# A change to a kernel

A Trainium2 kernel in Tile for eight cores. Each change is traced through the code before it is run; then its result is given, and at the end why.

## The inputs

From the reference program:

~~~python
kernel_name = 'mk_xattn_ffn_d1_seqx_r4_7722c1'
~~~

The reference program's inputs, by name, type and shape, before any split over the cores:

~~~text
x: bfloat16 [32, 128, 256]
ctx_512: bfloat16 [32, 128, 128]
L0_xattn_Wq: bfloat16 [256, 256]
L0_xattn_bq: bfloat16 [256]
L0_xattn_Wk: bfloat16 [128, 256]
L0_xattn_bk: bfloat16 [256]
L0_xattn_Wv: bfloat16 [128, 256]
L0_xattn_bv: bfloat16 [256]
L0_xattn_Wo: bfloat16 [256, 256]
L0_xattn_bo: bfloat16 [256]
L0_ffn_router_w: bfloat16 [256, 8]
L0_ffn_router_b: bfloat16 [8]
L0_ffn_routed_w1: bfloat16 [8, 256, 128]
L0_ffn_routed_w3: bfloat16 [8, 256, 128]
L0_ffn_routed_w2: bfloat16 [8, 128, 256]
L0_ffn_shared_w1: bfloat16 [2, 256, 128]
L0_ffn_shared_w3: bfloat16 [2, 256, 128]
L0_ffn_shared_w2: bfloat16 [2, 128, 256]
~~~

## The kernel

This version passes the check below.

~~~python
import concourse.bass as bass
import concourse.tile as tile
from concourse import mybir
from concourse.libnrt import PhysicalAddress, get_dma_mask_from_physical, logical_to_physical_core_id
from concourse.masks import make_identity
class Plan:
    def __init__(self):
        self.t = {}
    def key(self, name):
        return name if isinstance(name, str) else ".".join(str(x) for p in name for x in (p if isinstance(p, tuple) else (p,)))
    def add(self, name, fn):
        self.t[self.key(name)] = fn
    def fn(self, name):
        return self.t.get(self.key(name))
ORDER = """
st1.0 wu.0 st1.1 ctt ag1.1 ag1.0 wu.2 ctv wu.1 ep1.0 st1.2 pw1.0 kp.1 ag1.2 st1.3 kp.0 bqf ln1.1 bkp ln1.0
kv.1.0 ag1.3 lt.0 ep1.1 kv.0.0 pw1.1 kv.1.1 xv.0 vp.0 vp.1 ln1.3 ln1.2 lq.0.0 kv.0.1 lq.0.1 qv.0.0 qv.0.1 xb.2
lt.1 sc.0.0 xv.1 xb.1 vv.1 ex.0.0 sc.0.2 xb.0 ex.0.1 vv.0 lq.1.0 ex.0.3 xb.3 sc.1.0 qv.1.0 ex.0.2 sc.1.2
ex.1.0 lq.1.1 av.0.0 ex.1.2 qv.1.1 av.0.2 ex.1.3 sc.3.2 rc.0 ex.1.1 om.0 sc.2.0 ex.3.2 sc.2.2 ex.2.1 ot.0
ex.2.0 av.1.0 ov.0 ex.2.3 sc.3.0 ex.2.2 av.1.2 ex.3.0 rd.0 rc.1 ex.3.1 wo.0 om.1 ex.3.3 ot.1 st2.0 av.3.0 tbl
ov.1 av.3.2 ag2.0 ep2.0 rd.1 pw2.0 rc.3 wo.1 na.0 av.2.0 st2.1 av.2.2 ag2.1 nt.0 ep2.1 pw2.1 nv.0 rc.2 up.0.8
na.1 om.2 nt.1 om.3 si.0.8 ot.2 nv.1 ot.3 ov.2 rl.0 mu.0.8 ov.3 wo.2 lg.0 mx.0 wo.3 st2.2 d.0 up.0.1 th.0
ag2.2 mi.0 gt.0 oh.0 ep2.2 st2.3 om2.0 up.0.0 si.0.1 gp.0 ag2.3 pw2.2 ep2.3 mu.0.1 gtr.0 pw2.3 si.0.0 na.2
up.0.3 gTv.0 na.3 gw.0 nt.2 mu.0.0 si.0.3 nt.3 nv.2 dn.0.8 mu.0.3 nv.3 up.2.1 ck0 rl.2 ck1 up.1.3 si.2.1 lg.2
mx.2 up.1.0 si.1.3 mi.2 d.2 up.1.8 oh.2 th.2 si.1.0 mu.1.3 gbe.0 gt.2 up.0.2 si.1.8 mu.1.0 om2.2 ckm up.1.1
si.0.2 mu.1.8 gp.2 gtr.2 mu.2.1 dn.1.8 mu.0.2 gTv.2 up.2.8 si.1.1 ckv gw.2 up.3.3 mu.1.1 si.2.8 up.1.2 mu.2.8
si.3.3 up.2.2 mu.3.3 si.1.2 up.2.3 mu.1.2 si.2.2 sg.1.3 up.2.0 sg.1.1 si.2.3 sg.0.0 dn.1.1 sg.0.2 gbe.2 si.2.0
sg.0.3 dn.0.2 sg.1.2 mu.2.3 dn.0.3 dn.1.2 mu.2.2 dn.1.3 sg.1.0 mu.2.0 dn.1.0 sg.0.1 dn.0.0 rc0.1.0 dn.0.1
dn.2.8 up.3.2 rc0.0.0 up.3.8 si.3.2 up.3.0 si.3.8 sg.2.0 guard sg.2.1 dn.2.0 si.3.0 send.0 sg.2.2 dn.2.1
sg.2.3 mu.3.2 dn.2.3 up.3.1 sg.3.2 mu.3.8 mu.3.0 si.3.1 dn.3.8 dn.3.2 sg.3.0 sg.3.3 dn.2.2 mu.3.1 dn.3.3
rc0.2.0 dn.3.0 sg.3.1 dn.3.1 send.1 rc0.3.128 rc0.3.0 send.2
"""
NCORE = 8
F32 = mybir.dt.float32
BF = mybir.dt.bfloat16
FP = mybir.dt.float16
U32 = mybir.dt.uint32
I32 = mybir.dt.int32
ACT = mybir.ActivationFunctionType
ALU = mybir.AluOpType
ET = mybir.EngineType
NH = 16
DK = 16
EPS = 1e-5
MODE = ("AAAAA", "AAAAA", "AAAAA", "AAAAA")
OV_A = (3,)
NA_A = ()
NV_A = (3,)
def input_shard_spec():
    rows = (("core_a", "core_b", "hbm"), None, None)
    return {"x": rows, "ctx_512": rows}
def kernel(tc: tile.TileContext, ins: dict, outs: list) -> None:
    nc = tc.nc
    out = outs[0]
    x_d, ctx_d = ins["x"], ins["ctx_512"]
    V, S, G, T, SP = nc.vector, nc.scalar, nc.gpsimd, nc.tensor, nc.sync
    with (
        tc.sbuf_pool(name="const", bufs=1) as cp,
        tc.sbuf_pool(name="work", bufs=1) as wk,
        tc.sbuf_pool(name="ring", bufs=4) as rg,
        tc.tile_pool(name="dram", bufs=1, space=bass.MemoryType.DRAM) as dp,
        tc.tile_pool(name="ps_s", bufs=6, space=bass.MemoryType.PSUM) as ps_s,
        tc.tile_pool(name="ps_a", bufs=1, space=bass.MemoryType.PSUM) as ps_a,
    ):
        xs = cp.tile([128, 4, 256], BF, name="xs")
        cs = cp.tile([128, 4, 128], BF, name="cs")
        wq = cp.tile([128, 2, 256], BF, name="wq")
        wkk = cp.tile([128, 256], BF, name="wkk")
        wv = cp.tile([128, 256], BF, name="wv")
        wo = cp.tile([128, 2, 256], BF, name="wo")
        rw = cp.tile([128, 2, 8], BF, name="rw")
        w1 = cp.tile([128, 10, 2, 128], BF, name="w1")
        w3 = cp.tile([128, 10, 2, 128], BF, name="w3")
        w2 = cp.tile([128, 10, 256], BF, name="w2")
        rb = cp.tile([128, 8], BF, name="rb")
        bqk = cp.tile([128, 2, 2], BF, name="bqk")
        bqf = cp.tile([128, 2, 2], F32, name="bqf")
        bvo = cp.tile([128, 2, 256], BF, name="bvo")
        xb = cp.tile([128, 4, 256], FP, name="xb")
        lands = [cp.tile([128, NCORE, n, 256], BF, name="land%d" % i) for i, n in enumerate((2, 1, 1))]
        res = cp.tile([128, 4, 256], BF, name="res")
        idb = cp.tile([128, 128], BF, name="idb")
        idf = cp.tile([128, 128], FP, name="idf")
        ones = cp.tile([128, 128], BF, name="ones")
        vaug = cp.tile([128, 4, NH, DK + 1], FP, name="vaug")
        mhalf = cp.tile([128, 4], F32, name="mhalf")
        ckt = [cp.tile([128, 4 * NH], (F32, BF)[i], name="ckt%d" % i) for i in range(2)]
        low = cp.tile([1, 1], I32, name="low")
        slows = {n: cp.tile([128, 2, 128], BF, name="slow" + n) for n in ("s", "h", "hg", "m", "mg")}
        smx = cp.tile([128, 4], F32, name="smx")
        snm = cp.tile([128, 4], F32, name="snm")
        sE = cp.tile([128, 4, 128], BF, name="sE")
        iot = cp.tile([128, 8], U32, name="iot")
        par = cp.tile([128, 2], F32, name="par")
        bkp = cp.tile([128, 2], F32, name="bkp")
        pi = cp.tile([128, 1], I32, name="pi")
        pj = cp.tile([128, 1], I32, name="pj")
        actd = cp.tile([128, 2], F32, name="actd")
        ctT = wk.tile([128, 4, 128], BF, name="ctT")
        ke = [wk.tile([128, 2, 512], FP, name="ke%d" % p) for p in range(2)]
        qT = wk.tile([128, 4, 2, 128], FP, name="qT")
        rza = wk.tile([128, 4, NH], F32, name="rza")
        xn2T = wk.tile([128, 2, 512], FP, name="xn2T")
        gb = wk.tile([128, 8, 512], FP, name="gb")
        acc2 = [ps_a.tile([128, 2, 256], F32, name="acc%d" % i) for i in range(2)]
        acc = [acc2[b % 2][:, b // 2, :] for b in range(4)]
        xr = x_d.rearrange("b p d -> p b d")
        def wview(n):
            return ins[n].rearrange("e (p k) h -> p e k h", k=2)
        ALL = {ET.PE, ET.Activation, ET.DVE, ET.Pool, ET.SP}
        def front():
            SP.dma_start(out=xs[:, 0:2, :], in_=xr[:, 0:2, :])
            S.dma_start(out=cs[:], in_=ctx_d.rearrange("b p d -> (b p) d").rearrange("(p j) d -> p j d", j=4))
            V.memset(ones[:, 0:128], 1.0)
            make_identity(nc, idb[:])
            V.memset(rb[:].bitcast(F32), 0.0)
            SP.dma_start(out=xs[:, 2:4, :], in_=xr[:, 2:4, :])
            S.dma_start(out=wkk[:], in_=ins["L0_xattn_Wk"][:, :])
            SP.dma_start(out=wq[:], in_=ins["L0_xattn_Wq"].rearrange("(p k) n -> p k n", k=2))
            with nc.allow_non_contiguous_dma(reason="biases, one element per partition"):
                for i, n in enumerate(("bq", "bk")):
                    S.dma_start(out=bqk[:, i, :], in_=ins["L0_xattn_" + n].rearrange("(m p) -> p m", p=128))
            SP.dma_start(out=wv[:], in_=ins["L0_xattn_Wv"][:, :])
            SP.dma_start(out=bvo[:, 0, :], in_=ins["L0_xattn_bv"][:].unsqueeze(0).to_broadcast([128, 256]))
            SP.dma_start(out=bvo[:, 1, :], in_=ins["L0_xattn_bo"][:].unsqueeze(0).to_broadcast([128, 256]))
            SP.dma_start(out=wo[:], in_=ins["L0_xattn_Wo"].rearrange("(p k) n -> p k n", k=2))
            SP.dma_start(out=rb[0:1, :], in_=ins["L0_ffn_router_b"][:].unsqueeze(0))
            SP.dma_start(out=rw[:], in_=ins["L0_ffn_router_w"].rearrange("(p k) e -> p k e", k=2))
            SP.dma_start(out=w1[:, 8:10], in_=wview("L0_ffn_shared_w1"))
            SP.dma_start(out=w3[:, 8:10], in_=wview("L0_ffn_shared_w3"))
            SP.dma_start(out=w2[:, 8:10], in_=ins["L0_ffn_shared_w2"].rearrange("e p d -> p e d"))
            SP.dma_start(out=w1[:, 0:8], in_=wview("L0_ffn_routed_w1"))
            SP.dma_start(out=w3[:, 0:8], in_=wview("L0_ffn_routed_w3"))
            SP.dma_start(out=w2[:, 0:8], in_=ins["L0_ffn_routed_w2"].rearrange("e p d -> p e d"))
            S.activation(actd[:], ones[:, 0:2], ACT.Exp, scale=0.0)
            wm = ps_s.tile([128, 512], F32, name="wm", tag="s")
            for _ in range(5):
                T.matmul(wm[:], lhsT=ones[:, 0:128], rhs=ones[:, 0:1].to_broadcast([128, 512]), start=True, stop=True)
            V.memset(mhalf[:], -0.5)
            V.memset(vaug[:, :, :, DK:DK + 1], 1.0)
            G.iota(pi[:], pattern=[[1, 1]], base=0, channel_multiplier=1)
            V.tensor_scalar(pj[:], pi[:], 4, 1, op0=ALU.logical_shift_right, op1=ALU.bitwise_and)
            G.iota(iot[:], pattern=[[1, 8]], base=0, channel_multiplier=0, allow_small_or_imprecise_dtypes=True)
            V.tensor_copy(idf[:], idb[:])
            V.tensor_copy(par[:, 1:2], pj[:])
            V.tensor_scalar(par[:, 0:1], par[:, 1:2], -1.0, 1.0, op0=ALU.mult, op1=ALU.add)
        P = Plan()
        D = {}
        slow = {}
        def ps(tag, key, shape, dt=F32):
            if slow:
                n = shape[1] if len(shape) == 2 else shape[1] * shape[2] if len(shape) == 3 else shape[1] * shape[2] * shape[3]
                v = slow["ps"][0:shape[0], :]
                v = (v if dt == F32 else v.bitcast(dt))[:, 0:n]
                if len(shape) == 3:
                    v = v.rearrange("p (a b) -> p a b", b=shape[2])
                if len(shape) == 4:
                    v = v.rearrange("p (a b c) -> p a b c", b=shape[2], c=shape[3])
                D[key] = v
                return v
            D[key] = ps_s.tile(shape, dt, name=key[0] if isinstance(key, tuple) else key, tag=tag)
            return D[key]
        def ring(name, bufs):
            return slow[name] if slow else rg.tile([128, 2, 128], BF, name=name, bufs=bufs)
        def add(name, eng, dur, deps, fn, **kw):
            P.add(name, fn)
        C = 0.0008
        mv1 = [wk.tile([128, 2, 2], F32, name="mv1%d" % h) for h in range(2)]
        ve1 = [wk.tile([128, 2], F32, name="ve1%d" % h) for h in range(2)]
        rs1 = [wk.tile([128, 2], F32, name="rs1%d" % h) for h in range(2)]
        xn1 = [wk.tile([128, 2, 256], FP, name="xn1%d" % h) for h in range(2)]
        xT1 = [wk.tile([128, 2, 256], FP, name="xT1%d" % h) for h in range(2)]
        st1 = [wk.tile([128, 6], F32, name="st1%d" % b) for b in range(4)]
        def t_ln1(h):
            mv, ve, rs, xn, xT = mv1[h], ve1[h], rs1[h], xn1[h], xT1[h]
            for j in range(2):
                b = 2 * h + j
                add(("st1", b), "V", 0.335, [], lambda b=b: V.bn_stats(st1[b][:], xs[:, b, :]), ready=(2.47, 3.5)[h])
                add(("ag1", b), "V", 0.075, [("st1", b)], lambda b=b, j=j: V.bn_aggr(mv[:, j, :], st1[b][:]))
            add(("ep1", h), "V", 0.07, [("ag1", 2 * h), ("ag1", 2 * h + 1)], lambda: V.tensor_scalar(ve[:], mv[:, :, 1], EPS, None, op0=ALU.add))
            add(("pw1", h), "G", 0.664, [("ep1", h)], lambda: G.tensor_tensor(rs[:], ve[:], mhalf[:, 0:2], op=ALU.pow))
            for j in range(2):
                b = 2 * h + j
                e = "G" if b == 3 else "V"
                add(("ln1", b), e, 1.19 if e == "G" else 0.256, [("pw1", h)], lambda b=b, j=j, e=e: (G if e == "G" else V).tensor_scalar(
                    xn[:, j, :], xs[:, b, :], mv[:, j, 0:1], rs[:, j:j + 1], op0=ALU.subtract, op1=ALU.mult))
            def lt():
                px = ps("s", ("px", h), [128, 2, 2, 128], FP)
                for k in range(2):
                    for j in range(2):
                        T.transpose(px[:, k, j, :], xn[:, j, k::2], idf[:])
            add(("lt", h), "P", 512 * C, [("ln1", 2 * h), ("ln1", 2 * h + 1)], lt, alloc=[("s", ("px", h))])
            add(("xv", h), "V", 0.331, [("lt", h)], lambda: V.tensor_copy(xT[:], D["px", h][:].rearrange("p k j t -> p k (j t)")), uses=[("px", h)])
            for m in range(2):
                tag = "s"
                def lq(m=m, tag=tag):
                    pq = ps(tag, ("pq", h, m), [128, 2, 128])
                    for k in range(2):
                        T.matmul(pq[:], lhsT=wq[:, k, m * 128:(m + 1) * 128], rhs=xT[:, k, :], start=k == 0, stop=k == 1)
                e = "A" if h == 0 else "V"
                add(("lq", h, m), "P", 768 * C, [("xv", h)], lq, alloc=[(tag, ("pq", h, m))])
                add(("qv", h, m), e, 0.36 if e == "A" else 0.39, [("lq", h, m), "bqf"],
                    lambda m=m, e=e: addp(S if e == "A" else V, qT[:, 2 * h:2 * h + 2, m, :], D["pq", h, m][:], bqf[:, 0, m:m + 1]), uses=[("pq", h, m)])
        def addp(eng, dst, src, b):
            if eng is S:
                S.activation(dst, src, ACT.Identity, bias=b)
            else:
                eng.tensor_scalar(dst, src, b, None, op0=ALU.add)
        def cpy(eng, dst, src):
            if eng is S:
                S.copy(dst, src)
            else:
                eng.tensor_copy(dst, src)
        for i in range(3):
            def wu(i=i):
                w = ps("s", ("wu", i), [128, 512])
                T.matmul(w[:], lhsT=ones[:, 0:128], rhs=ones[:, 0:1].to_broadcast([128, 512]), start=True, stop=True)
            add(("wu", i), "P", 0.427, [], wu, alloc=[("s", ("wu", i))], bonus=-100.0 - i)
        add("bqf", "G", 0.12, [], lambda: G.tensor_copy(bqf[:], bqk[:]), ready=5.0, bonus=30.0)
        add("bkp", "G", 0.12, ["bqf"], lambda: G.tensor_scalar(bkp[:], par[:], bqf[:, 1, 1:2], None, op0=ALU.mult), bonus=30.0)
        def ctt():
            pt = ps("s", "pt", [128, 4, 128], BF)
            for j in range(4):
                T.transpose(pt[:, j, :], cs[:, j, :], idb[:])
        add("ctt", "P", 512 * C, [], ctt, alloc=[("s", "pt")], ready=3.0)
        add("ctv", "V", 0.331, ["ctt"], lambda: V.tensor_copy(
            ctT[:].rearrange("d b (j q) -> d b j q", j=4), D["pt"][:].rearrange("d j (b q) -> d b j q", b=4)), uses=["pt"])
        for m in range(2):
            def kp(m=m):
                pk = ps("s", ("pk", m), [128, 512])
                T.matmul(pk[:], lhsT=wkk[:, m * 128:(m + 1) * 128], rhs=ctT[:].rearrange("p b t -> p (b t)"), start=True, stop=True)
            def kv(m, c0, c1):
                for p in range(2):
                    if m == 0:
                        V.tensor_scalar(ke[p][:, m, c0:c1], D["pk", m][:, c0:c1], bqf[:, 1, m:m + 1], par[:, p:p + 1], op0=ALU.add, op1=ALU.mult)
                    else:
                        S.activation(ke[p][:, m, c0:c1], D["pk", m][:, c0:c1], ACT.Identity, bias=bkp[:, p:p + 1], scale=par[:, p:p + 1])
            add(("kp", m), "P", 0.6, ["ctv"], kp, alloc=[("s", ("pk", m))])
            e = "VA"[m]
            add(("kv", m, 0), e, (0.64, 0.69)[m], [("kp", m), "bqf" if m == 0 else "bkp"], lambda m=m, kv=kv: kv(m, 0, 128), uses=[("pk", m)], bonus=20.0)
            add(("kv", m, 1), e, (1.17, 1.12)[m], [("kp", m), "bqf" if m == 0 else "bkp"], lambda m=m, kv=kv: kv(m, 128, 512), uses=[("pk", m)])
        t_ln1(0)
        t_ln1(1)
        for h in range(2):
            tag = "s"
            def vp(h=h, tag=tag):
                pv = ps(tag, ("pv", h), [128, 2, 256])
                for j in range(2):
                    T.matmul(pv[:, j, :], lhsT=ctT[:, 2 * h + j, :], rhs=wv[:], start=True, stop=True)
            add(("vp", h), "P", 1024 * C * 0.7, ["ctv"], vp, alloc=[(tag, ("pv", h))], ready=6.5)
            add(("vv", h), "V", 0.6, [("vp", h)], lambda h=h: V.tensor_tensor(
                vaug[:, 2 * h:2 * h + 2, :, 0:DK], D["pv", h][:].rearrange("p b (h d) -> p b h d", d=DK),
                bvo[:, 0, :].rearrange("p (h d) -> p h d", d=DK).unsqueeze(1).to_broadcast([128, 2, NH, DK]), op=ALU.add), uses=[("pv", h)])
        ET_ = {}
        for b in range(4):
            add(("xb", b), "G", 0.62, [], lambda b=b: G.tensor_tensor(xb[:, b, :], xs[:, b, :], bvo[:, 1, :], op=ALU.add), ready=6.0)
        for h in range(2):
            add(("rd", h), "P", 0.3, [("xb", h), ("xb", h + 2)], lambda h=h: T.matmul(
                acc2[h][:], lhsT=idf[:], rhs=xb[:, h::2, :], start=True, stop=False, skip_group_check=True), banks=[h])
        on_ = [wk.tile([128, NH, DK], FP, name="on%d" % b) for b in range(4)]
        oT_ = [wk.tile([128, 2, 128], FP, name="oT%d" % b) for b in range(4)]
        st2 = [wk.tile([128, 6], F32, name="st2%d" % b) for b in range(4)]
        mv2 = [wk.tile([128, 2], F32, name="mv2%d" % b) for b in range(4)]
        ve2 = [wk.tile([128, 1], F32, name="ve2%d" % b) for b in range(4)]
        rs2 = [wk.tile([128, 1], F32, name="rs2%d" % b) for b in range(4)]
        xn2 = [wk.tile([128, 256], FP, name="xn2%d" % b) for b in range(4)]
        et_ = [[wk.tile([128, 2, 2, 128], BF, name="et%d%d" % (b, g)) for g in range(4)] for b in range(4)]
        def t_att(b):
            h = b // 2
            for g0 in (0, 2):
                def sc(g0=g0):
                    pss = [ps("s", ("sc", b, g0 + i), [128, 2, 2, 128]) for i in range(2)]
                    for m in range(2):
                        for p in range(2):
                            for i in range(2):
                                r = slice(32 * (g0 + i), 32 * (g0 + i) + 32)
                                T.matmul(pss[i][:, m, p, :], lhsT=ke[p][r, m, b * 128:(b + 1) * 128], rhs=qT[r, b, m, :], start=True, stop=True, skip_group_check=True)
                add(("sc", b, g0), "P", 0.4, [("kv", 0, min(b, 1)), ("kv", 1, min(b, 1)), ("qv", h, 0), ("qv", h, 1)], sc,
                    alloc=[("s", ("sc", b, g0 + i)) for i in range(2)], bonus=20.0 - 2 * b)
                for g in (g0, g0 + 1):
                    add(("ex", b, g), "A", 0.478, [("sc", b, g0)], lambda g=g: S.activation(et_[b][g][:], D["sc", b, g][:], ACT.Exp, scale=0.25),
                        uses=[("sc", b, g)], bonus=30.0 - 4 * b - g)
                def av(g0=g0):
                    if g0 == 0:
                        ps("s", ("po", b), [128, NH, DK + 1])
                    for g in (g0, g0 + 1):
                        for m in range(2):
                            for p in range(2):
                                hd = m * 8 + 2 * g + p
                                T.matmul(D["po", b][:, hd, :], lhsT=et_[b][g][:, m, p, :], rhs=vaug[:, b, hd, :], start=True, stop=True, skip_group_check=True)
                add(("av", b, g0), "P", 0.35, [("ex", b, g0), ("ex", b, g0 + 1), ("vv", h), ("av", b, 0) if g0 else None], av,
                    alloc=[("s", ("po", b))] if g0 == 0 else [], uses=[("po", b)] if g0 else [])
            add(("rc", b), "V", 0.165, [("av", b, 2)], lambda: V.reciprocal(rza[:, b, :], D["po", b][:, :, DK]), uses=[("po", b)])
            add(("om", b), "V", 0.335, [("rc", b)], lambda: V.tensor_tensor(
                on_[b][:], D["po", b][:, :, 0:DK], rza[:, b, :].unsqueeze(2).to_broadcast([128, NH, DK]), op=ALU.mult), uses=[("po", b)])
            def tr(key, src):
                p = ps("s", key, [128, 2, 128], FP)
                for k in range(2):
                    T.transpose(p[:, k, :], src[:, k::2], idf[:])
            add(("ot", b), "P", 256 * C, [("om", b)], lambda: tr(("pot", b), on_[b][:].rearrange("p h d -> p (h d)")), alloc=[("s", ("pot", b))])
            e, d = ("A", 0.264) if b in OV_A else ("V", 0.198)
            add(("ov", b), e, d, [("ot", b)], lambda e=e: cpy(S if e == "A" else V, oT_[b][:], D["pot", b][:]), uses=[("pot", b)])
            def wout():
                for k in range(2):
                    T.matmul(acc[b], lhsT=oT_[b][:, k, :], rhs=wo[:, k, :], start=False, stop=k == 1, skip_group_check=True)
            bk = [b % 2]
            add(("wo", b), "P", 512 * C, [("ov", b), ("rd", b % 2)], wout, banks=bk)
            add(("st2", b), "V", 0.335, [("wo", b)], lambda: V.bn_stats(st2[b][:], acc[b]), banks=bk)
            add(("ag2", b), "V", 0.075, [("st2", b)], lambda: V.bn_aggr(mv2[b][:], st2[b][:]))
            add(("ep2", b), "V", 0.07, [("ag2", b)], lambda: V.tensor_scalar(ve2[b][:], mv2[b][:, 1:2], EPS, None, op0=ALU.add))
            add(("pw2", b), "G", 0.505, [("ep2", b)], lambda: G.tensor_tensor(rs2[b][:], ve2[b][:], mhalf[:, 0:1], op=ALU.pow))
            if b in NA_A:
                add(("nm", b), "V", 0.08, [("pw2", b)], lambda: V.scalar_tensor_tensor(
                    ve2[b][:], mv2[b][:, 0:1], -1.0, rs2[b][:], op0=ALU.mult, op1=ALU.mult))
                add(("na", b), "A", 0.36, [("nm", b)], lambda: S.activation(
                    xn2[b][:], acc[b], ACT.Identity, bias=ve2[b][:, 0:1], scale=rs2[b][:, 0:1]), banks=bk)
            else:
                add(("na", b), "V", 0.452, [("pw2", b)], lambda: V.tensor_scalar(
                    xn2[b][:], acc[b], mv2[b][:, 0:1], rs2[b][:, 0:1], op0=ALU.subtract, op1=ALU.mult), banks=bk)
            e, d = ("A", 0.264) if b in NV_A else ("V", 0.198)
            add(("nt", b), "P", 256 * C, [("na", b)], lambda: tr(("px2", b), xn2[b]), alloc=[("s", ("px2", b))])
            add(("nv", b), e, d, [("nt", b)], lambda e=e: cpy(S if e == "A" else V, xn2T[:, :, b * 128:(b + 1) * 128], D["px2", b][:]), uses=[("px2", b)])
        for b in range(4):
            t_att(b)
        rzf = rza[:].rearrange("p b h -> p (b h)")
        add("ck0", "V", 0.12, [("rc", b) for b in range(4)], lambda: V.tensor_scalar(ckt[0][:], rzf, 2.0 ** -60, None, op0=ALU.is_ge), bonus=3.0)
        add("ck1", "V", 0.13, ["ck0"], lambda: V.scalar_tensor_tensor(ckt[1][:], rzf, 2.0 ** 60, ckt[0][:], op0=ALU.is_le, op1=ALU.mult), bonus=3.0)
        def ckm():
            p = ps("s", "ck", [1, 4 * NH])
            T.matmul(p[:], lhsT=ones[:, 0:1], rhs=ckt[1][:], start=True, stop=True)
        add("ckm", "P", 0.1, ["ck1"], ckm, alloc=[("s", "ck")], bonus=3.0)
        add("ckv", "V", 0.14, ["ckm"], lambda: V.tensor_reduce(low[:], D["ck"][:], axis=mybir.AxisListType.X, op=ALU.min), uses=["ck"], bonus=3.0)
        def exact():
            state = {k: D[k] for k in D}
            slow.update(slows)
            slow["ps"] = ps_s.tile([128, 512], F32, name="slowps", tag="s")
            cn = list(cnt)
            cnt[:] = [0] * 4
            def run(n):
                f = P.fn(n)
                if f:
                    f()
            run(("rd", 0)), run(("rd", 1))
            for b in range(4):
                for g in range(4):
                    sc = slow["ps"][:].rearrange("p (m a k) -> p m a k", m=2, a=2)
                    r = slice(32 * g, 32 * g + 32)
                    for m in range(2):
                        for p in range(2):
                            T.matmul(sc[:, m, p, :], lhsT=qT[r, b, m, :], rhs=ke[p][r, m, b * 128:(b + 1) * 128], start=True, stop=True, skip_group_check=True)
                    sj = slow["ps"][:].rearrange("p (j k) -> p j k", j=4)
                    V.tensor_reduce(smx[:], sj, axis=mybir.AxisListType.X, op=ALU.max)
                    V.tensor_scalar(snm[:], smx[:], -0.25, None, op0=ALU.mult)
                    for j in range(4):
                        S.activation(sE[:, j, :], sj[:, j, :], ACT.Exp, bias=snm[:, j:j + 1], scale=0.25)
                    st = slow["ps"][:].bitcast(BF)[:, 0:512].rearrange("p (j k) -> p j k", j=4)
                    for j in range(4):
                        T.transpose(st[:, j, :], sE[:, j, :], idb[:])
                    V.tensor_copy(et_[b][g][:].rearrange("p m a q -> p (m a) q"), st)
                for n in (("av", b, 0), ("av", b, 2), ("rc", b), ("om", b), ("ot", b), ("ov", b), ("wo", b), ("st2", b), ("ag2", b), ("ep2", b), ("pw2", b), ("nm", b), ("na", b), ("nt", b), ("nv", b)):
                    run(n)
            for lo in (0, 2):
                for n in ("rl", "lg", "mx", "mi", "d", "th", "oh", "gt", "om2", "gp", "gtr", "gTv", "gw", "gbe"):
                    run((n, lo))
            for b in range(4):
                for e in (8, 0, 1, 2, 3):
                    for n in ("up", "si", "h3", "hg", "mu", "sg", "dn"):
                        run((n, (b, e)))
            run(("rc0", 0, 0)), run(("rc0", 1, 0))
            for b in (2, 3):
                V.memset(xn2T[:, :, b * 128:(b + 1) * 128], 0.0)
            slow.clear()
            cnt[:] = cn
            D.clear()
            D.update(state)
            for u, past in under_way.items():
                copied = MODE[u[0]][(8, 0, 1, 2, 3).index(u[1])] in "CD"
                if not past >= ({"si", "h3"} if copied else {"mu"}):
                    V.memset(D["pp", u][:], 0.0)
                for n in "sh" if "mu" not in past else "m":
                    if (n, u) in D:
                        V.memset(D[n, u][:], 0.0)
        def guard():
            v = nc.values_load(low[0:1, 0:1], min_val=0, max_val=128)
            with tc.If(v != 128):
                exact()
        add("guard", "V", 0.1, ["ckv", ("gbe", 2), ("rc0", 0, 0), ("rc0", 1, 0)] + [("nv", b) for b in range(4)], guard)
        def t_router(lo):
            n = 2
            nm = "rt%d" % lo
            lg = wk.tile([128, n, 8], F32, name=nm + "lg")
            mx = wk.tile([128, n, 8], F32, name=nm + "mx")
            ix = wk.tile([128, n, 8], U32, name=nm + "ix")
            d = wk.tile([128, n, 1], F32, name=nm + "d")
            th = wk.tile([128, n, 1], F32, name=nm + "th")
            oh = wk.tile([128, n, 2, 8], F32, name=nm + "oh")
            gt = wk.tile([128, n, 2], F32, name=nm + "gt")
            gT = wk.tile([8, n, 128], FP, name=nm + "gT")
            gts = wk.tile([128, n, 8], FP, name=nm + "gts")
            def rl():
                pl = ps("s", ("pl", lo), [128, n, 8])
                for j in range(n):
                    T.matmul(pl[:, j, :], lhsT=ones[:, 0:128], rhs=rb[:], start=True, stop=False, skip_group_check=True)
                    for k in range(2):
                        T.matmul(pl[:, j, :], lhsT=xn2T[:, k, (lo + j) * 128:(lo + j + 1) * 128], rhs=rw[:, k, :], start=False, stop=k == 1, skip_group_check=True)
            add(("rl", lo), "P", 0.2, [("nv", lo), ("nv", lo + 1)], rl, alloc=[("s", ("pl", lo))])
            add(("lg", lo), "V", 0.081, [("rl", lo)], lambda: V.tensor_copy(lg[:], D["pl", lo][:]), uses=[("pl", lo)])
            add(("mx", lo), "V", 0.155, [("lg", lo)], lambda: [V.max(out=mx[:, j, :], in_=lg[:, j, :]) for j in range(n)])
            add(("mi", lo), "V", 0.155, [("mx", lo)], lambda: [V.max_index(ix[:, j, :], mx[:, j, :], lg[:, j, :]) for j in range(n)])
            add(("d", lo), "G", 0.147, [("mx", lo)], lambda: G.tensor_tensor(d[:], mx[:, :, 0:1], mx[:, :, 1:2], op=ALU.subtract))
            add(("th", lo), "A", 0.095, [("d", lo)], lambda: S.activation(th[:], d[:], ACT.Tanh, scale=0.5))
            add(("oh", lo), "V", 0.1, [("mi", lo)], lambda: V.tensor_tensor(
                oh[:], iot[:].unsqueeze(1).unsqueeze(1).to_broadcast([128, n, 2, 8]), ix[:, :, 0:2].unsqueeze(3).to_broadcast([128, n, 2, 8]), op=ALU.is_equal))
            add(("gt", lo), "G", 0.31, [("th", lo)], lambda: (
                G.tensor_scalar(gt[:, :, 0:1], th[:], 0.5, 0.5, op0=ALU.mult, op1=ALU.add),
                G.tensor_scalar(gt[:, :, 1:2], th[:], -0.5, 0.5, op0=ALU.mult, op1=ALU.add)))
            add(("om2", lo), "G", 0.195, [("gt", lo), ("oh", lo)], lambda: G.tensor_tensor(oh[:], oh[:], gt[:].unsqueeze(3).to_broadcast([128, n, 2, 8]), op=ALU.mult))
            add(("gp", lo), "G", 0.175, [("om2", lo)], lambda: G.tensor_tensor(gts[:], oh[:, :, 0, :], oh[:, :, 1, :], op=ALU.add))
            def gtr():
                p = ps("s", ("pgt", lo), [8, n, 128], FP)
                for j in range(n):
                    T.transpose(p[:, j, :], gts[:, j, :], idf[:])
            add(("gtr", lo), "P", 256 * C, [("gp", lo)], gtr, alloc=[("s", ("pgt", lo))])
            add(("gTv", lo), "A", 0.264, [("gtr", lo)], lambda: S.copy(gT[:], D["pgt", lo][:]), uses=[("pgt", lo)])
            gv = gb[:, :, lo * 128:(lo + n) * 128]
            gd = dp.tile([8, n * 128], FP, name=nm + "gd")
            add(("gw", lo), "S", 0.4, [("gTv", lo)], lambda: SP.dma_start(out=gd[:, :], in_=gT[:].rearrange("e n t -> e (n t)")))
            add(("gbe", lo), "S", 1.6, [("gw", lo)], lambda: SP.dma_start(out=gv, in_=gd[:, :].unsqueeze(0).to_broadcast([128, 8, n * 128])))
        t_router(0)
        t_router(2)
        cnt = [0] * 4
        downs = [[], [], [], []]
        under_way = {}
        def t_unit(b, es, bonus, mode):
            u = (b, es[0])
            gated = es[0] < 8
            r0 = b // 2 * 2
            hs = slice(b * 128, b * 128 + 128)
            def past(n):
                if not slow:
                    under_way.setdefault(u, set()).add(n)
            def up():
                past("up")
                pp = ps("s", ("pp", u), [128, 2, 2, 128])
                for a, wt in ((0, w1), (1, w3)):
                    for i, e in enumerate(es):
                        for k in range(2):
                            T.matmul(pp[:, a, i, :], lhsT=wt[:, e, k, :], rhs=xn2T[:, k, hs], start=k == 0, stop=k == 1, skip_group_check=True)
            def silu():
                past("si")
                D["s", u] = ring("s", 10)
                S.activation(D["s", u][:], D["pp", u][:, 0], ACT.Silu)
            def h3():
                past("h3")
                D["h", u] = ring("h", 10)
                S.copy(D["h", u][:], D["pp", u][:, 1])
            def h3g():
                t = ring("hg", 10)
                G.tensor_tensor(t[:], D["h", u][:], gb[:, es[0]:es[-1] + 1:4, hs], op=ALU.mult)
                D["h", u] = t
            def mul():
                past("mu")
                D["m", u] = ring("m", 12)
                V.tensor_tensor(D["m", u][:], D["s", u][:], D["h", u][:] if mode in "CD" else D["pp", u][:, 1], op=ALU.mult)
            def sgm():
                t = ring("mg", 10)
                (G if mode == "B" else V).tensor_tensor(t[:], D["m", u][:], gb[:, es[0]:es[-1] + 1:4, hs], op=ALU.mult)
                D["m", u] = t
            def down():
                if not slow:
                    del under_way[u]
                for i, e in enumerate(es):
                    cnt[b] += 1
                    T.matmul(acc[b], lhsT=D["m", u][:, i, :], rhs=w2[:, e, :], start=False, stop=cnt[b] == 10, skip_group_check=True)
            add(("up", u), "P", 0.5, [("nv", b)], up, alloc=[("s", ("pp", u))], bonus=bonus)
            add(("si", u), "A", 0.264, [("up", u), "tbl"], silu, uses=[("pp", u)], bonus=bonus)
            h = None
            if mode in "CD":
                add(("h3", u), "A", 0.264, [("up", u)], h3, uses=[("pp", u)], bonus=bonus)
                h = ("h3", u)
            if mode == "D" and gated:
                add(("hg", u), "G", 0.64, [("h3", u), ("gbe", r0)], h3g, bonus=bonus)
                h = ("hg", u)
            add(("mu", u), "V", 0.202 if h else 0.335, [("si", u), h], mul, uses=[] if h else [("pp", u)], bonus=bonus)
            last = ("mu", u)
            if gated and mode != "D":
                add(("sg", u), "G" if mode == "B" else "V", 0.64 if mode == "B" else 0.202, [("mu", u), ("gbe", r0)], sgm, bonus=bonus)
                last = ("sg", u)
            add(("dn", u), "P", 0.265, [last, ("na", b)], down, banks=[b % 2], bonus=bonus)
            downs[b].append(("dn", u))
        for b in range(4):
            for i, es in enumerate(((8, 9), (0, 4), (1, 5), (2, 6), (3, 7))):
                t_unit(b, es, (9.0, 6.0, 3.0, 0.0)[b] - 0.3 * i, MODE[b][i])
        add("tbl", "A", 1.38, [("ex", 3, g) for g in range(4)] + [("ex", b, 3) for b in range(3)], lambda: S.activation(actd[:], ones[:, 0:2], ACT.Silu, scale=0.0), bonus=50.0)
        def rc(name, eng, b, c0, c1, bonus):
            add((name, b, c0), eng, 0.05 + (c1 - c0) * 0.00104, downs[b], lambda: cpy(S if eng == "A" else V, res[:, b, c0:c1], acc[b][:, c0:c1]),
                banks=[b % 2], bonus=bonus)
        rc("rc0", "A", 0, 0, 256, 1.0)
        rc("rc0", "V", 1, 0, 256, 1.0)
        rc("rc0", "V", 2, 0, 256, 0.0)
        rc("rc0", "A", 3, 0, 128, 0.0)
        rc("rc0", "V", 3, 128, 256, 0.0)
        add(("send", 0), "G", 3.5, ["guard", ("rc0", 0, 0), ("rc0", 1, 0)], lambda: send(0, 0, 2), after=[("gbe", 2)], bonus=-100.0)
        add(("send", 1), "G", 2.0, [("rc0", 2, 0), ("send", 0)], lambda: send(1, 2, 1), bonus=-100.0)
        add(("send", 2), "G", 2.0, [("rc0", 3, 0), ("rc0", 3, 128), ("send", 1)], lambda: send(2, 3, 1), bonus=-100.0)
        outr = out.rearrange("(r b) p d -> p b r d", b=4)
        def send(i, lo, n):
            recv = cc.sems[i]
            for arm in tc.SwitchCoreId([ET.Pool, ET.SP], n=256):
                rank = arm.logical % NCORE
                root = arm.logical - rank
                me = arm.pa.phys
                if rank == 0:
                    total = 0
                    for r in range(1, NCORE):
                        src = logical_to_physical_core_id(root + r, arm.node_id_4, trn_type="TRN2")
                        total += bin(get_dma_mask_from_physical(src, me)).count("1")
                    if i == 0:
                        cc.wait_entry_barrier(synchronizes=[t[:] for t in lands])
                    SP.dma_start(outr[:, lo:lo + n, 0, :], res[:, lo:lo + n, :])
                    cc.wait_inc(recv, total, acquire=[lands[i][:]])
                    for j in range(lo, lo + n):
                        SP.dma_start(outr[:, j, 1:, :], lands[i][:, 1:, j - lo, :])
                else:
                    dst = logical_to_physical_core_id(root, arm.node_id_4, trn_type="TRN2")
                    pa = PhysicalAddress.from_phys(dst, node_id=arm.node_id_4)
                    cc.remote_dma(
                        lands[i][:, rank], res[:, lo:lo + n, :], remote_sem=recv,
                        pid=pa.pnc, routing_id=pa.rid, dma_engine_mask=get_dma_mask_from_physical(me, dst),
                    )
        with tc.collective(replica_groups=[list(range(NCORE))], shared_outs=[t[:] for t in lands], sems=3) as cc:
            with tc.manual_schedule(engines=ALL):
                front()
                for name in ORDER.split():
                    P.fn(name)()
~~~

## The check

Each version is built for the chip and then run in the instruction-level simulator with its race detector on. The run must end, and the outputs must be finite and agree with the reference within bounds. A version can fail by a data race, a semaphore race, a deadlock, NaN or inf, wrong values, a read of memory that it has not written, or a refusal by the build. The simulator fills memory that was never written with NaN and refuses most reads of bytes that still belong to an earlier tile. Tile gives a tile its slot at its first write; tiles of one tag take their slots in the order in which the code first writes them, while other ready work may be reordered; a deadlock over slots is found when the kernel is built.

## Change 1, to the kernel above

~~~diff
--- before.py
+++ after.py
@@ -13,22 +13,22 @@
     def fn(self, name):
         return self.t.get(self.key(name))
 ORDER = """
-st1.0 wu.0 st1.1 ctt ag1.1 ag1.0 wu.2 ctv wu.1 ep1.0 st1.2 pw1.0 kp.1 ag1.2 st1.3 kp.0 bqf ln1.1 bkp ln1.0
-kv.1.0 ag1.3 lt.0 ep1.1 kv.0.0 pw1.1 kv.1.1 xv.0 vp.0 vp.1 ln1.3 ln1.2 lq.0.0 kv.0.1 lq.0.1 qv.0.0 qv.0.1 xb.2
-lt.1 sc.0.0 xv.1 xb.1 vv.1 ex.0.0 sc.0.2 xb.0 ex.0.1 vv.0 lq.1.0 ex.0.3 xb.3 sc.1.0 qv.1.0 ex.0.2 sc.1.2
-ex.1.0 lq.1.1 av.0.0 ex.1.2 qv.1.1 av.0.2 ex.1.3 sc.3.2 rc.0 ex.1.1 om.0 sc.2.0 ex.3.2 sc.2.2 ex.2.1 ot.0
-ex.2.0 av.1.0 ov.0 ex.2.3 sc.3.0 ex.2.2 av.1.2 ex.3.0 rd.0 rc.1 ex.3.1 wo.0 om.1 ex.3.3 ot.1 st2.0 av.3.0 tbl
-ov.1 av.3.2 ag2.0 ep2.0 rd.1 pw2.0 rc.3 wo.1 na.0 av.2.0 st2.1 av.2.2 ag2.1 nt.0 ep2.1 pw2.1 nv.0 rc.2 up.0.8
-na.1 om.2 nt.1 om.3 si.0.8 ot.2 nv.1 ot.3 ov.2 rl.0 mu.0.8 ov.3 wo.2 lg.0 mx.0 wo.3 st2.2 d.0 up.0.1 th.0
-ag2.2 mi.0 gt.0 oh.0 ep2.2 st2.3 om2.0 up.0.0 si.0.1 gp.0 ag2.3 pw2.2 ep2.3 mu.0.1 gtr.0 pw2.3 si.0.0 na.2
-up.0.3 gTv.0 na.3 gw.0 nt.2 mu.0.0 si.0.3 nt.3 nv.2 dn.0.8 mu.0.3 nv.3 up.2.1 ck0 rl.2 ck1 up.1.3 si.2.1 lg.2
-mx.2 up.1.0 si.1.3 mi.2 d.2 up.1.8 oh.2 th.2 si.1.0 mu.1.3 gbe.0 gt.2 up.0.2 si.1.8 mu.1.0 om2.2 ckm up.1.1
-si.0.2 mu.1.8 gp.2 gtr.2 mu.2.1 dn.1.8 mu.0.2 gTv.2 up.2.8 si.1.1 ckv gw.2 up.3.3 mu.1.1 si.2.8 up.1.2 mu.2.8
-si.3.3 up.2.2 mu.3.3 si.1.2 up.2.3 mu.1.2 si.2.2 sg.1.3 up.2.0 sg.1.1 si.2.3 sg.0.0 dn.1.1 sg.0.2 gbe.2 si.2.0
-sg.0.3 dn.0.2 sg.1.2 mu.2.3 dn.0.3 dn.1.2 mu.2.2 dn.1.3 sg.1.0 mu.2.0 dn.1.0 sg.0.1 dn.0.0 rc0.1.0 dn.0.1
-dn.2.8 up.3.2 rc0.0.0 up.3.8 si.3.2 up.3.0 si.3.8 sg.2.0 guard sg.2.1 dn.2.0 si.3.0 send.0 sg.2.2 dn.2.1
-sg.2.3 mu.3.2 dn.2.3 up.3.1 sg.3.2 mu.3.8 mu.3.0 si.3.1 dn.3.8 dn.3.2 sg.3.0 sg.3.3 dn.2.2 mu.3.1 dn.3.3
-rc0.2.0 dn.3.0 sg.3.1 dn.3.1 send.1 rc0.3.128 rc0.3.0 send.2
+st1.0 wu.0 st1.1 ctt ag1.0 st1.3 wu.2 ctv wu.1 ag1.3 ag1.1 kp.1 ep1.0 st1.2 pw1.0 kp.0 ag1.2 ep1.1 bqf ln1.1
+bkp pw1.1 ln1.0 kv.1.0 kv.0.0 lt.0 xb.2 kv.1.1 vp.0 xv.0 vp.1 ln1.2 ln1.3 lq.0.1 vv.0 lq.0.0 qv.0.1 vv.1
+qv.0.0 xb.1 lt.1 kv.0.1 sc.0.2 xb.0 sc.0.0 ex.0.2 xb.3 rd.0 ex.0.1 xv.1 sc.1.2 ex.0.0 rd.1 lq.1.1 ex.1.2
+lq.1.0 qv.1.1 ex.1.3 sc.1.0 qv.1.0 ex.0.3 av.0.0 sc.2.2 ex.1.1 av.0.2 ex.1.0 sc.2.0 rc.0 ex.2.3 av.1.0 om.0
+ex.2.0 av.1.2 ot.0 ex.2.1 sc.3.2 ov.0 rc.1 ex.2.2 wo.0 om.1 sc.3.0 ex.3.3 st2.0 ot.1 av.2.0 ex.3.1 ov.1 av.2.2
+ag2.0 ex.3.0 ep2.0 wo.1 pw2.0 rc.2 ex.3.2 av.3.0 st2.1 tbl av.3.2 ag2.1 ep2.1 na.0 pw2.1 om.2 nt.0 na.1 ot.2
+ov.2 nt.1 nv.0 wo.2 nv.1 rc.3 rl.0 st2.2 up.1.3 om.3 ag2.2 ot.3 ep2.2 lg.0 si.1.3 pw2.2 up.1.1 mx.0 ov.3 mi.0
+d.0 oh.0 na.2 th.0 wo.3 gt.0 si.1.1 mu.1.3 nt.2 om2.0 st2.3 up.1.0 gp.0 nv.2 gtr.0 ag2.3 si.1.0 up.2.8 ep2.3
+mu.1.1 gTv.0 pw2.3 up.2.3 mu.1.0 si.2.8 gw.0 up.1.2 na.3 si.2.3 si.1.2 mu.2.3 nt.3 up.2.0 nv.3 mu.1.2 si.2.0
+mu.2.8 rl.2 up.3.8 lg.2 mx.2 up.0.3 si.3.8 mi.2 d.2 up.0.0 th.2 gbe.0 mu.3.8 si.0.3 gt.2 oh.2 up.3.2 mu.2.0
+om2.2 si.0.0 mu.0.3 gp.2 up.1.8 mu.0.0 si.3.2 gtr.2 mu.3.2 up.0.2 gTv.2 ck0 si.1.8 ck1 up.0.1 gw.2 si.0.2 ck2
+mu.1.8 up.0.8 ckb mu.0.2 si.0.1 dn.1.8 mu.0.1 si.0.8 up.3.3 ckw sg.1.1 up.2.1 sg.0.0 si.3.3 sg.0.2 dn.1.1
+sg.1.3 si.2.1 dn.0.0 mu.0.8 dn.0.2 gbe.2 mu.2.1 dn.1.3 sg.1.0 dn.0.8 sg.1.2 dn.1.0 sg.0.1 sg.0.3 dn.1.2 ck3
+dn.0.1 rc0.1.0 dn.0.3 mu.3.3 up.2.2 rc0.0.0 up.3.1 send.0 si.2.2 ckm dn.2.8 si.3.1 ckv up.3.0 mu.2.2 mu.3.1
+dn.3.8 si.3.0 sg.2.3 sg.2.1 dn.2.3 sg.3.2 sg.2.2 dn.2.1 sg.2.0 dn.2.2 sg.3.3 ckl dn.2.0 dn.3.2 rc0.2.0 dn.3.3
+sg.3.1 send.1 mu.3.0 dn.3.1 sg.3.0 dn.3.0 rc0.3.128 rc0.3.0 send.2
 """
 NCORE = 8
 F32 = mybir.dt.float32
@@ -84,9 +84,11 @@
         ones = cp.tile([128, 128], BF, name="ones")
         vaug = cp.tile([128, 4, NH, DK + 1], FP, name="vaug")
         mhalf = cp.tile([128, 4], F32, name="mhalf")
-        ckt = [cp.tile([128, 4 * NH], (F32, BF)[i], name="ckt%d" % i) for i in range(2)]
+        ckt = [cp.tile([128, 4 * NH], F32, name="ckt%d" % i) for i in range(2)]
+        ok = cp.tile([128, 2], BF, name="ok")
+        oks = cp.tile([128, NCORE, 2], BF, name="oks")
+        okm = cp.tile([128, 1], BF, name="okm")
         low = cp.tile([1, 1], I32, name="low")
-        slows = {n: cp.tile([128, 2, 128], BF, name="slow" + n) for n in ("s", "h", "hg", "m", "mg")}
         smx = cp.tile([128, 4], F32, name="smx")
         snm = cp.tile([128, 4], F32, name="snm")
         sE = cp.tile([128, 4, 128], BF, name="sE")
@@ -146,22 +148,9 @@
             V.tensor_scalar(par[:, 0:1], par[:, 1:2], -1.0, 1.0, op0=ALU.mult, op1=ALU.add)
         P = Plan()
         D = {}
-        slow = {}
         def ps(tag, key, shape, dt=F32):
-            if slow:
-                n = shape[1] if len(shape) == 2 else shape[1] * shape[2] if len(shape) == 3 else shape[1] * shape[2] * shape[3]
-                v = slow["ps"][0:shape[0], :]
-                v = (v if dt == F32 else v.bitcast(dt))[:, 0:n]
-                if len(shape) == 3:
-                    v = v.rearrange("p (a b) -> p a b", b=shape[2])
-                if len(shape) == 4:
-                    v = v.rearrange("p (a b c) -> p a b c", b=shape[2], c=shape[3])
-                D[key] = v
-                return v
             D[key] = ps_s.tile(shape, dt, name=key[0] if isinstance(key, tuple) else key, tag=tag)
             return D[key]
-        def ring(name, bufs):
-            return slow[name] if slow else rg.tile([128, 2, 128], BF, name=name, bufs=bufs)
         def add(name, eng, dur, deps, fn, **kw):
             P.add(name, fn)
         C = 0.0008
@@ -323,42 +312,48 @@
         for b in range(4):
             t_att(b)
         rzf = rza[:].rearrange("p b h -> p (b h)")
+        MIN = dict(axis=mybir.AxisListType.X, op=ALU.min)
         add("ck0", "V", 0.12, [("rc", b) for b in range(4)], lambda: V.tensor_scalar(ckt[0][:], rzf, 2.0 ** -60, None, op0=ALU.is_ge), bonus=3.0)
         add("ck1", "V", 0.13, ["ck0"], lambda: V.scalar_tensor_tensor(ckt[1][:], rzf, 2.0 ** 60, ckt[0][:], op0=ALU.is_le, op1=ALU.mult), bonus=3.0)
+        add("ck2", "V", 0.13, ["ck1"], lambda: V.tensor_reduce(ok[:], ckt[1][:].rearrange("p (a b) -> p a b", a=2), **MIN), bonus=3.0)
+        def ckb():
+            cc.remote_dma_broadcast_einops(oks[:], ok[:], remote_sem=cc.sems[3], repeat="R p f -> S p R f")
+        add("ckb", "G", 1.0, ["ck2"], ckb)
+        add("ckw", "G", 0.2, ["ckb", ("gp", 2)], lambda: cc.wait_inc(cc.sems[3], 16, acquire=[oks[:]]))
+        add("ck3", "V", 0.13, ["ckw"], lambda: V.tensor_reduce(okm[:], oks[:].rearrange("p r f -> p (r f)"), **MIN))
         def ckm():
-            p = ps("s", "ck", [1, 4 * NH])
-            T.matmul(p[:], lhsT=ones[:, 0:1], rhs=ckt[1][:], start=True, stop=True)
-        add("ckm", "P", 0.1, ["ck1"], ckm, alloc=[("s", "ck")], bonus=3.0)
-        add("ckv", "V", 0.14, ["ckm"], lambda: V.tensor_reduce(low[:], D["ck"][:], axis=mybir.AxisListType.X, op=ALU.min), uses=["ck"], bonus=3.0)
+            p = ps("s", "ck", [1, 1])
+            T.matmul(p[:], lhsT=okm[:], rhs=ones[:, 0:1], start=True, stop=True)
+        add("ckm", "P", 0.1, ["ck3"], ckm, alloc=[("s", "ck")])
+        add("ckv", "V", 0.08, ["ckm"], lambda: V.tensor_copy(low[:], D["ck"][:]), uses=["ck"])
+        def ckl():
+            D["low"] = nc.values_load(low[0:1, 0:1], min_val=0, max_val=128)
+        add("ckl", "V", 0.35, ["ckv"], ckl)
         def exact():
-            state = {k: D[k] for k in D}
-            slow.update(slows)
-            slow["ps"] = ps_s.tile([128, 512], F32, name="slowps", tag="s")
-            cn = list(cnt)
-            cnt[:] = [0] * 4
             def run(n):
                 f = P.fn(n)
                 if f:
                     f()
+            cnt[:] = [0] * 4
             run(("rd", 0)), run(("rd", 1))
             for b in range(4):
                 for g in range(4):
-                    sc = slow["ps"][:].rearrange("p (m a k) -> p m a k", m=2, a=2)
+                    s = ps("s", "exact", [128, 2, 2, 128])
                     r = slice(32 * g, 32 * g + 32)
                     for m in range(2):
                         for p in range(2):
-                            T.matmul(sc[:, m, p, :], lhsT=qT[r, b, m, :], rhs=ke[p][r, m, b * 128:(b + 1) * 128], start=True, stop=True, skip_group_check=True)
-                    sj = slow["ps"][:].rearrange("p (j k) -> p j k", j=4)
-                    V.tensor_reduce(smx[:], sj, axis=mybir.AxisListType.X, op=ALU.max)
+                            T.matmul(s[:, m, p, :], lhsT=qT[r, b, m, :], rhs=ke[p][r, m, b * 128:(b + 1) * 128], start=True, stop=True, skip_group_check=True)
+                    V.tensor_reduce(smx[:], s[:].rearrange("p m a k -> p (m a) k"), axis=mybir.AxisListType.X, op=ALU.max)
                     V.tensor_scalar(snm[:], smx[:], -0.25, None, op0=ALU.mult)
                     for j in range(4):
-                        S.activation(sE[:, j, :], sj[:, j, :], ACT.Exp, bias=snm[:, j:j + 1], scale=0.25)
-                    st = slow["ps"][:].bitcast(BF)[:, 0:512].rearrange("p (j k) -> p j k", j=4)
+                        S.activation(sE[:, j, :], s[:, j // 2, j % 2, :], ACT.Exp, bias=snm[:, j:j + 1], scale=0.25)
+                    t = ps("s", "exactT", [128, 4, 128], BF)
                     for j in range(4):
-                        T.transpose(st[:, j, :], sE[:, j, :], idb[:])
-                    V.tensor_copy(et_[b][g][:].rearrange("p m a q -> p (m a) q"), st)
-                for n in (("av", b, 0), ("av", b, 2), ("rc", b), ("om", b), ("ot", b), ("ov", b), ("wo", b), ("st2", b), ("ag2", b), ("ep2", b), ("pw2", b), ("nm", b), ("na", b), ("nt", b), ("nv", b)):
-                    run(n)
+                        T.transpose(t[:, j, :], sE[:, j, :], idb[:])
+                    V.tensor_copy(et_[b][g][:].rearrange("p m a q -> p (m a) q"), t[:])
+                for n in ("av.0", "av.2", "rc", "om", "ot", "ov", "wo", "st2", "ag2", "ep2", "pw2", "nm", "na", "nt", "nv"):
+                    n = n.split(".")
+                    run((n[0], b) + tuple(int(i) for i in n[1:]))
             for lo in (0, 2):
                 for n in ("rl", "lg", "mx", "mi", "d", "th", "oh", "gt", "om2", "gp", "gtr", "gTv", "gw", "gbe"):
                     run((n, lo))
@@ -366,25 +361,9 @@
                 for e in (8, 0, 1, 2, 3):
                     for n in ("up", "si", "h3", "hg", "mu", "sg", "dn"):
                         run((n, (b, e)))
-            run(("rc0", 0, 0)), run(("rc0", 1, 0))
-            for b in (2, 3):
-                V.memset(xn2T[:, :, b * 128:(b + 1) * 128], 0.0)
-            slow.clear()
-            cnt[:] = cn
-            D.clear()
-            D.update(state)
-            for u, past in under_way.items():
-                copied = MODE[u[0]][(8, 0, 1, 2, 3).index(u[1])] in "CD"
-                if not past >= ({"si", "h3"} if copied else {"mu"}):
-                    V.memset(D["pp", u][:], 0.0)
-                for n in "sh" if "mu" not in past else "m":
-                    if (n, u) in D:
-                        V.memset(D[n, u][:], 0.0)
-        def guard():
-            v = nc.values_load(low[0:1, 0:1], min_val=0, max_val=128)
-            with tc.If(v != 128):
-                exact()
-        add("guard", "V", 0.1, ["ckv", ("gbe", 2), ("rc0", 0, 0), ("rc0", 1, 0)] + [("nv", b) for b in range(4)], guard)
+            for n in P.t:
+                if n[0:3] == "rc0" or n[0] == "rc0":
+                    run(n)
         def t_router(lo):
             n = 2
             nm = "rt%d" % lo
@@ -430,45 +409,35 @@
         t_router(2)
         cnt = [0] * 4
         downs = [[], [], [], []]
-        under_way = {}
         def t_unit(b, es, bonus, mode):
             u = (b, es[0])
             gated = es[0] < 8
             r0 = b // 2 * 2
             hs = slice(b * 128, b * 128 + 128)
-            def past(n):
-                if not slow:
-                    under_way.setdefault(u, set()).add(n)
             def up():
-                past("up")
                 pp = ps("s", ("pp", u), [128, 2, 2, 128])
                 for a, wt in ((0, w1), (1, w3)):
                     for i, e in enumerate(es):
                         for k in range(2):
                             T.matmul(pp[:, a, i, :], lhsT=wt[:, e, k, :], rhs=xn2T[:, k, hs], start=k == 0, stop=k == 1, skip_group_check=True)
             def silu():
-                past("si")
-                D["s", u] = ring("s", 10)
+                D["s", u] = rg.tile([128, 2, 128], BF, name="s", bufs=10)
                 S.activation(D["s", u][:], D["pp", u][:, 0], ACT.Silu)
             def h3():
-                past("h3")
-                D["h", u] = ring("h", 10)
+                D["h", u] = rg.tile([128, 2, 128], BF, name="h", bufs=10)
                 S.copy(D["h", u][:], D["pp", u][:, 1])
             def h3g():
-                t = ring("hg", 10)
+                t = rg.tile([128, 2, 128], BF, name="hg", bufs=10)
                 G.tensor_tensor(t[:], D["h", u][:], gb[:, es[0]:es[-1] + 1:4, hs], op=ALU.mult)
                 D["h", u] = t
             def mul():
-                past("mu")
-                D["m", u] = ring("m", 12)
+                D["m", u] = rg.tile([128, 2, 128], BF, name="m", bufs=12)
                 V.tensor_tensor(D["m", u][:], D["s", u][:], D["h", u][:] if mode in "CD" else D["pp", u][:, 1], op=ALU.mult)
             def sgm():
-                t = ring("mg", 10)
+                t = rg.tile([128, 2, 128], BF, name="mg", bufs=10)
                 (G if mode == "B" else V).tensor_tensor(t[:], D["m", u][:], gb[:, es[0]:es[-1] + 1:4, hs], op=ALU.mult)
                 D["m", u] = t
             def down():
-                if not slow:
-                    del under_way[u]
                 for i, e in enumerate(es):
                     cnt[b] += 1
                     T.matmul(acc[b], lhsT=D["m", u][:, i, :], rhs=w2[:, e, :], start=False, stop=cnt[b] == 10, skip_group_check=True)
@@ -500,11 +469,11 @@
         rc("rc0", "V", 2, 0, 256, 0.0)
         rc("rc0", "A", 3, 0, 128, 0.0)
         rc("rc0", "V", 3, 128, 256, 0.0)
-        add(("send", 0), "G", 3.5, ["guard", ("rc0", 0, 0), ("rc0", 1, 0)], lambda: send(0, 0, 2), after=[("gbe", 2)], bonus=-100.0)
-        add(("send", 1), "G", 2.0, [("rc0", 2, 0), ("send", 0)], lambda: send(1, 2, 1), bonus=-100.0)
-        add(("send", 2), "G", 2.0, [("rc0", 3, 0), ("rc0", 3, 128), ("send", 1)], lambda: send(2, 3, 1), bonus=-100.0)
+        add(("send", 0), "G", 3.5, ["ckw", ("rc0", 0, 0), ("rc0", 1, 0)], lambda: send(cc, 0, 0, 2), after=[("gbe", 2)], bonus=-100.0)
+        add(("send", 1), "G", 2.0, [("rc0", 2, 0), ("send", 0)], lambda: send(cc, 1, 2, 1), bonus=-100.0)
+        add(("send", 2), "G", 2.0, [("rc0", 3, 0), ("rc0", 3, 128), ("send", 1), "ckl"], lambda: send(cc, 2, 3, 1), bonus=-100.0)
         outr = out.rearrange("(r b) p d -> p b r d", b=4)
-        def send(i, lo, n):
+        def send(cc, i, lo, n):
             recv = cc.sems[i]
             for arm in tc.SwitchCoreId([ET.Pool, ET.SP], n=256):
                 rank = arm.logical % NCORE
@@ -528,8 +497,14 @@
                         lands[i][:, rank], res[:, lo:lo + n, :], remote_sem=recv,
                         pid=pa.pnc, routing_id=pa.rid, dma_engine_mask=get_dma_mask_from_physical(me, dst),
                     )
-        with tc.collective(replica_groups=[list(range(NCORE))], shared_outs=[t[:] for t in lands], sems=3) as cc:
+        with tc.collective(replica_groups=[list(range(NCORE))], shared_outs=[t[:] for t in lands] + [oks[:]], sems=4) as cc:
             with tc.manual_schedule(engines=ALL):
                 front()
                 for name in ORDER.split():
                     P.fn(name)()
+        with tc.If(D["low"] != 128):
+            with tc.collective(replica_groups=[list(range(NCORE))], shared_outs=[t[:] for t in lands], sems=3) as c2:
+                with tc.manual_schedule(engines=ALL):
+                    exact()
+                    for i, lo, n in ((0, 0, 2), (1, 2, 1), (2, 3, 1)):
+                        send(c2, i, lo, n)
~~~

### Trace

1. Hunks in order.
 - `ORDER`: a new issue sequence for all engines; adds `ck2 ckb ckw ck3 ckl`, drops `guard`.
 - Tiles: `ckt` both F32; new `ok` [128,2] BF, `oks` [128,8,2] BF, `okm` [128,1] BF; `slows` removed.
 - `ps` and `ring` lose the slow branch. Ring tiles come from `rg`: `s` 10, `h` 10, `hg` 10, `m` 12, `mg` 10 bufs, the same numbers as before.
 - Check: `ck2` reduces to `ok`, `ckb` broadcasts it, `ckw` waits for 16 on `cc.sems[3]`, `ck3` reduces, `ckm` is a [1,1] matmul in tag `s`, `ckv` copies to `low`, `ckl` loads a register.
 - `exact` uses ordinary tiles and reruns every `rc0`.
 - `send` takes the collective; `sems=4`; `oks[:]` joins the shared outputs.
 - The fallback moves to `tc.If(D["low"] != 128)` after the collective, with its own collective `c2`.

2. New names. `ok` is written by `ck2` before `ckb`; `oks` is written by the remote broadcast and acquired by `ckw` before `ck3`; `okm` is written before `ckm`. `D["low"]` is set by `ckl`, which stands in ORDER, before the `If`. The matmul has 128 partitions of `okm` against `ones[:, 0:1]`, so a healthy sum is 128 and the test value agrees. VectorE reads PSUM in `ckv` into SBUF, one PSUM input, legal.

3. Does `ckw` meet its increments? 8 cores would give 16 if each sender counts 2. The body of `remote_dma_broadcast_einops` is not printed, so the count cannot be settled here. `sems=4` gives `sems[3]` a place of its own beside the three `send` semaphores. How `wait_entry_barrier` behaves on rank 0 after the broadcast is likewise not printed.

4. Does early `rd` read unwritten `xb`? The order is `xb.2 ... xb.1 ... xb.0 ... xb.3 rd.0 ... rd.1`; all four slices are written first. `acc2[0]` is opened by `rd.0` with start=True, before `wo.0`, and `acc2[1]` by `rd.1` before `wo.1`. In `ORDER`, later matmuls into those banks use start=False, so no second clear of the bank occurs there.

5. PSUM tag `s`, 6 slots.
 - Early: `pk1, pk0, px0`; then with `vp` and `lq` the peak is 4 (`pk0, pv1, pq01, pq00`).
 - At `sc.0.0`: `px1` plus four score tiles is 5. At `sc.2.0`: `po0` plus four scores is 5. At `av.1.0`: `po0, po1` and three scores is 5. At `av.2.0`: 5.
 - Late: `up.2.8` makes 4, `up.0.0` makes 4, and `ckm` makes 3 with `pp` of 2.2 and 3.1.
 The peak is 5 of 6, so the order itself frees enough PSUM slots.

6. Ring `m`, 12 slots. `D["m", u] = rg.tile([128, 2, 128], BF, name="m", bufs=12)` is first written in `mul` on VectorE. For a gated unit the last reader is `sgm`, which reads `D["m", u]` and writes an `mg` tile; for unit 8 the last reader is `down`. With MODE all "A", `sgm` runs on `V`. So the slots of gated units come back only through `sg`.

7. Run the `mu` tokens of the new ORDER up to the first `sg`:
 - 1: 1.3, 2: 1.1, 3: 1.0, 4: 2.3, 5: 1.2, 6: 2.8, 7: 3.8, 8: 2.0, 9: 0.3, 10: 0.0, 11: 3.2, 12: 1.8.
 - 13: `mu.0.2`; then `dn.1.8`; then 14: `mu.0.1`; then `si.0.8 up.3.3 ckw sg.1.1`.
 After `mu.1.8` all 12 slots are held. No `sg` and no `dn` stands earlier in the list.

8. Can `mu.0.2` proceed? It wants a slot. `dn.1.8` on PE needs only `mu.1.8` and earlier work such as `na.1` and `na.3`, and PE reaches it after `up.0.8`, whose PSUM slot is free (3 live). So PE can run `dn.1.8`, slot 12 returns, and `mu.0.2` takes it. This one closes, because the releaser is on another engine.

9. Can `mu.0.1` proceed? Again 12 are held: 1.3, 1.1, 1.0, 2.3, 1.2, 2.8, 3.8, 2.0, 0.3, 0.0, 3.2, 0.2. Candidates for release:
 - `sg.1.1`, the first `sg`, is on VectorE behind `mu.0.1`.
 - `dn.2.8` and `dn.3.8` are on PE, but PE order after `dn.1.8` is `up.3.3 up.2.1 dn.1.1 ...`, and `dn.1.1` reads the `mg` tile of `sg.1.1`. `dn.2.8` stands well after that.
 So `mu.0.1` waits for `sg.1.1` or `dn.2.8`; both wait for `mu.0.1` when each engine keeps the listed order. That is a cycle over slots.

10. Is that count a misreading of what was accepted before? The old list gives `mu` 0.8, 0.1, 0.0, then `dn.0.8`, then 0.3, 1.3, 1.0, 1.8, 2.1, `dn.1.8`, 0.2, 1.1, 2.8, 3.3, 1.2, then `sg.1.3`. Held at the peak: 15 minus... corrected by listing: 0.1, 0.0, 0.3, 1.3, 1.0, 2.1, 0.2, 1.1, 2.8, 3.3, 1.2, which is 11. Eleven fits 12. The new list needs 13, because it delays the first `sg` and moves `dn.2.8` and `dn.3.8` late.

11. Could a reorder rescue it? `sg.1.1` is data-ready (`mu.1.1` and `gbe.0` precede), so a scheduler free to move it ahead would escape. The code wraps the list in `tc.manual_schedule(engines=ALL)` with all five engines in `ALL`, which reads as fixing each engine's sequence. Its body is not printed, so this is the remaining doubt.

12. Other rings. `s` is taken by `si` and freed by `mu`; only a handful are live, far under 10. `mg` is freed by `dn` and stays under 10. The fallback repeats units one at a time and adds no pressure.

13. `exact`: keys such as `"rc0.0.0"` match `n[0:3] == "rc0"`, `"av.0".split(".")` yields `("av", b, 0)`, and `cnt` resets so each `acc[b]` stops at 10. No fault there.

14. Weighing. The slot cycle at `mu.0.1` is met when the kernel is built, before any simulated semaphore or value matters, and does not depend on timing if the listed order is kept. The unprinted broadcast and barrier bodies are lesser risks. The forecast is a deadlock over the `m` slots.

Verdict before the run: it deadlocks (chance of passing: 24 in 100).

### Result

The version deadlocked.

~~~text
concourse.bass_interp.DeadlockException: Deadlock detected!
Tile m_843 (needed by I-844, InstTensorTensor from kernel.py::435) is waiting for a slot of tag 'm' (without tag= or offset=, a tile's tag is its name) of pool 'ring' (bufs=12); all of that tag's slots are held by m_625, m_659, m_672, m_691, m_706, m_710, m_756, m_772, m_777, m_789, m_796, m_837.
If the tiles on a line above must be live at the same time, raise bufs= for their tag or give some of them another tag.
Core 0, ins I-858, InstTensorTensor from kernel.py::438 deadlocked waiting for instruction I-844, InstTensorTensor from kernel.py::435 to start in instruction I-858
Core 0, ins I-869, InstTensorTensor from kernel.py::438 deadlocked waiting for instruction I-858, InstTensorTensor from kernel.py::438 to start in instruction I-869
Core 0, ins I-873, InstTensorTensor from kernel.py::438 deadlocked waiting for instruction I-869, InstTensorTensor from kernel.py::438 to start in instruction I-873
Core 0, ins I-874, InstMatmult from kernel.py::443 deadlocked waiting for instruction I-858, InstTensorTensor from kernel.py::438 to complete in instruction I-874
Core 0, ins I-875, InstMatmult from kernel.py::443 deadlocked waiting for instruction I-858, InstTensorTensor from kernel.py::438 to complete in instruction I-875
Core 0, ins I-875, InstMatmult from kernel.py::443 deadlocked waiting for instruction I-874, InstMatmult from kernel.py::443 to start in instruction I-875
Core 0, ins I-880, InstMatmult from kernel.py::443 deadlocked waiting for instruction I-875, InstMatmult from kernel.py::443 to start in instruction I-880
Core 0, ins I-881, InstMatmult from kernel.py::443 deadlocked waiting for instruction I-869
~~~

## Trying a fix

Step 9 found this fault: I-844 is the multiply of `mu.0.1`, and the twelve holders from m_625 to m_837 are the tiles counted there. I-858 at line 438 is `sg.1.1`, queued behind it. The listed order needs 13 slots; a repair must supply them without moving `sg`.

~~~diff
--- before.py
+++ after.py
@@ -432,5 +432,5 @@
                 D["h", u] = t
             def mul():
-                D["m", u] = rg.tile([128, 2, 128], BF, name="m", bufs=12)
+                D["m", u] = rg.tile([128, 2, 128], BF, name="m", bufs=14)
                 V.tensor_tensor(D["m", u][:], D["s", u][:], D["h", u][:] if mode in "CD" else D["pp", u][:, 1], op=ALU.mult)
             def sgm():
~~~

With 14 slots every `mu` before `sg.1.1` has a tile even before `dn.1.8` returns one, and later tokens hold at most 12 in list order. Two more slots cost 1 KiB per partition, less than the removed `slows` gave back. The risk is a fault that the deadlock hid, in the broadcast of `ok`, the entry barrier or the second collective under `tc.If`; the printed order and the other slot counts show none. Chance of passing: 75 in 100.

The patched version passed the check.

The pass confirms that more `m` slots cure the build's deadlock; the patched version was not run on a chip. It undoes nothing and gives up 1 KiB of SBUF per partition. Thirteen slots suffice by count, and the fourteenth lets `mu.0.1` go before `dn.1.8`. The cause's "must supply them without moving `sg`" is false: `sg.1.1` could also stand before `mu.0.1`, since `mu.1.1` and `gbe.0` precede it.

## Why change 1 failed

A tile's first write waits for a slot of its tag, as the message says, and that slot cannot be freed by an instruction that the same engine holds behind the write. `manual_schedule` keeps the order of `ORDER` on each engine. The passing kernel also has `bufs=12`, but its order protected it: thirteen `mu` precede `sg.1.3`, and `dn.0.8` and `dn.1.8` free two, so at most 11 tiles are live there.

On a chip. The build stops while the instructions are being ordered, so no program exists and nothing reaches a chip.

The trace in hindsight. The forecast was right. Steps 7 to 9 decided it.

Step 10, "15 minus", is false: thirteen `mu` precede `sg.1.3`, less two. Its listing of 11 is right. Also in step 10, "moves `dn.2.8` and `dn.3.8` late" is false as a cause: both already stood after the first `sg`. What changed is that `mu.2.3`, `mu.2.0`, `mu.3.2` and `mu.3.8` moved ahead of the first `sg` while `mu.2.1` and `mu.3.3` moved behind it, which takes 11 to 13; `mu.0.8` and `dn.0.8` both moved behind it and cancel.

Step 11's doubt about unprinted `manual_schedule` is settled: VectorE kept the listed order. Step 3 rested on left-out lines; each sender adds 2, so the broadcast gives the 16 that `ckw` announces, and the patched version passed with it.

To carry over. When a hand-written issue order changes, recount the live tiles of each ring tag at every first write, crediting only releases that can run before it; a release placed later on the same in-order engine does not count.
